# A change to a kernel

A Trainium2 kernel in raw Bass. Each change is traced through the code before it is run; then its result is given, and at the end why.

## The inputs

From the reference program:

~~~python
kernel_name = 'mk_adj_ffn_d1_adj_r2_c0cf47'
_drawn_inputs = setup_inputs
def setup_inputs(seed: int=0):
    np.random.seed(seed)
    _w = jnp.asarray
    def _rec_inputs():
        import jax
        import jax.numpy as jnp
        _gk = jax.random.key(seed)
        x = 7.22e-05 + 1 * jax.random.normal(jax.random.fold_in(_gk, 1), (64, 128, 512), jnp.float32)
        _a = jax.random.bernoulli(jax.random.fold_in(_gk, 2), 0.125, (64, 128, 128))
        _a = jnp.logical_or(_a, jnp.swapaxes(_a, -1, -2))
        _a = jnp.logical_or(_a, jnp.eye(128, dtype=bool))
        _af = _a.astype(jnp.float32)
        _af = _af * jax.random.uniform(jax.random.fold_in(_gk, 3), (64, 128, 128), jnp.float32, 0.05, 4.42607)
        adj = _af
        return (x, adj)
    x, adj = _rec_inputs()
    def _L0_gnn_setup():
        import jax, jax.numpy as jnp
        import numpy as np
        NUM_HEADS = 16
        key = jax.random.key(seed)
        ks = jax.random.split(key, 7)
        B, N, D = (16, 256, 512)
        return {'x': jax.random.normal(ks[0], (B, N, D), dtype=jnp.float32), 'spatial_encoding': jax.random.normal(ks[1], (B, N, N), dtype=jnp.float32), 'edge_encoding': jax.random.normal(ks[2], (B, N, N), dtype=jnp.float32), 'Wq': jax.random.normal(ks[3], (D, D), dtype=jnp.float32) * D ** (-0.5), 'Wk': jax.random.normal(ks[4], (D, D), dtype=jnp.float32) * D ** (-0.5), 'Wv': jax.random.normal(ks[5], (D, D), dtype=jnp.float32) * D ** (-0.5), 'Wo': jax.random.normal(ks[6], (D, D), dtype=jnp.float32) * D ** (-0.5)}
    _L0_gnn_all = _L0_gnn_setup()
    _L0_gnn_in = {k: v for k, v in _L0_gnn_all.items() if k in ('Wq', 'Wk', 'Wv', 'Wo')}
    del _L0_gnn_all
    def _L0_ffn_setup():
        import jax, jax.numpy as jnp
        import numpy as np
        B, S, D, E, K = (4, 1024, 512, 8, 2)
        EPS, W_THRES, TEMP = (0.0001, 0.1, 1.0)
        key = jax.random.key(seed)
        k1, k2, k3, k4, k5 = jax.random.split(key, 5)
        x = jax.random.normal(k1, (B, S, D), dtype=jnp.float32)
        gate_W = jax.random.normal(k2, (D, E), dtype=jnp.float32) * 0.02
        gate_b = jnp.zeros((E,), dtype=jnp.float32)
        expert_W = jax.random.normal(k3, (E, D, D), dtype=jnp.float32) * 0.02
        expert_b = jnp.zeros((E, D), dtype=jnp.float32)
        return {'x': x, 'gate_W': gate_W, 'gate_b': gate_b, 'expert_W': expert_W, 'expert_b': expert_b}
    _L0_ffn_all = _L0_ffn_setup()
    _L0_ffn_in = {k: v for k, v in _L0_ffn_all.items() if k in ('gate_W', 'gate_b', 'expert_W', 'expert_b')}
    del _L0_ffn_all
    return {'x': x, 'adj': adj, 'L0_gnn_Wq': _L0_gnn_in['Wq'], 'L0_gnn_Wk': _L0_gnn_in['Wk'], 'L0_gnn_Wv': _L0_gnn_in['Wv'], 'L0_gnn_Wo': _L0_gnn_in['Wo'], 'L0_ffn_gate_W': _L0_ffn_in['gate_W'], 'L0_ffn_gate_b': _L0_ffn_in['gate_b'], 'L0_ffn_expert_W': _L0_ffn_in['expert_W'], 'L0_ffn_expert_b': _L0_ffn_in['expert_b']}
def setup_inputs(seed=0):
    import zlib
    import numpy as np
    out = dict(_drawn_inputs(seed))
    spreads = {'L0_ffn_gate_b': (0.0, 0.1), 'L0_ffn_expert_b': (0.0, 0.1)}
    factors = {}
    for name, (base, spread) in spreads.items():
        noise = np.random.default_rng([zlib.crc32(name.encode()), seed]).standard_normal(out[name].shape)
        drawn = base * np.exp(spread * noise) if base else spread * noise
        out[name] = jnp.asarray(drawn.astype(out[name].dtype))
    for name, factor in factors.items():
        out[name] = (out[name] * factor).astype(out[name].dtype)
    return out
~~~

## The kernel

This version passes the check below. Parts that the changes do not touch are left out, as marked.

~~~python
import numpy as np
import concourse.bass as bass
from concourse import mybir
from contextlib import ExitStack
P = 128
B = 64
D = 512
DC = D // P
H = 16
HD = D // H
HC = P // HD
E = 8
K = 2
# ... lines 14 to 18 left out
T = B * P
# ... lines 20 to 23 left out
W = D + 1 + E
RING = 3
DUMMY = (1 + E - 1) * P
C_ID, C_SEL, C_REV, C_BASE, C_ROW, C_TRI = 0, P, P + E, P + E + 2 * E, P + 2 * E + 2 * E, P + 4 * E + 1
C_MULT = C_TRI + P
C_TILE = C_MULT + B
C_DEP = C_TILE + TILES
C_TOK = C_DEP + TILES
C_DUM = C_TOK + B
C_ALL = C_DUM + E
# ... lines 34 to 47 left out
def build(nc, x, adj, WqT, WkT, WvT, WoT, gate_W, gate_b, expert_W, expert_b, consts, out):
    f32, f32r, bf16, i32 = mybir.dt.float32, mybir.dt.float32r, mybir.dt.bfloat16, mybir.dt.int32
    ALU, ACT, AX = mybir.AluOpType, mybir.ActivationFunctionType, mybir.AxisListType
    x_lists = nc.dram_tensor("x_lists", [ROWS, W], f32, kind="Internal").ap()
    kq_parts = nc.dram_tensor("kq_parts", [2, 4, 2, P, D], f32, kind="Internal").ap()
    e_parts = nc.dram_tensor("e_parts", [2, E * DC, P, D], f32, kind="Internal").ap()
    top = ExitStack()
    with top:
# ... lines 56 to 59 left out
        def sem(name):
            return top.enter_context(nc.semaphore(name))
        def sems(name, n):
            return [sem(f"{name}{i}") for i in range(n)]
        const = sb(top, "const", [P, C_ALL])
        ident = const[:, C_ID:C_ID + P]
        fill = sb(top, "fill", [P, 2, E])
# ... lines 67 to 73 stand in the diff
def phase_a(nc, v):
    f32, f32r, bf16, i32 = v["f32"], v["f32r"], v["bf16"], v["i32"]
# ... lines 76 to 82 stand in the diff
    with mem:
        def sb(name, shape, dt=f32):
            return v["sb"](mem, name, shape, dt)
        def pb(name):
            return v["pb"](mem, name, [P, 512], f32)
        w_hi = {n: sb(f"w{n}_hi", [P, DC, D], f32r) for n in "kqvo"}
        w_lo = {n: sb(f"w{n}_lo", [P, DC, D], f32r) for n in "kqvo"}
        gate_w = sb("gate_w", [P, DC, HD])
        gate_bias = sb("gate_bias", [P, E])
        tri = sb("tri", [P, P], bf16)
        ones = sb("ones", [P, P], bf16)
        half = sb("half", [P, 2])
        xin = sb("xin", [P, 4, D])
        xres = sb("xres", [P, 2, D])
        bias = sb("bias", [P, 4, P])
# ... lines 98 to 103 left out
        vv = sb("vv", [P, 4, D])
        prob = sb("prob", [P, 2, DC, HC, P])
# ... lines 106 to 110 left out
        xn2 = sb("xn2", [P, 4, W])
# ... lines 112 to 118 left out
        mask = sb("mask", [P, K, 2, E])
        mask_sum = sb("mask_sum", [P, 3, E], bf16)
        m1, m2, kmax, den, e2 = (sb(n, [P, 2]) for n in ("m1", "m2", "kmax", "den", "e2"))
        wgt = sb("wgt", [P, K, 2])
        wtot = sb("wtot", [P, 2])
        place = sb("place", [P, 2, E])
        place_k = sb("place_k", [P, K, 2, E])
        posf = sb("posf", [P, K, 2])
        pos = sb("pos", [P, 2, K, 2], i32)
        comb_k = sb("comb_k", [P, K, 2, E])
        spare_end = sb("spare_end", [P, E - 1, 1 + E])
        e_stage = sb("e_stage", [P, D])
        e_hi = sb("e_hi", [P, D], f32r)
        e_lo = sb("e_lo", [P, D], f32r)
        ps_s = [pb("ps_s0"), pb("ps_s1")]
        ps_t = pb("ps_t")
        ps_o = pb("ps_o")
        ps_p = [pb("ps_p0"), pb("ps_p1")]
# ... lines 137 to 145 stand in the diff
        kd_out, qd_out = sem("kd_out"), sem("qd_out")
        qs_in, ks_in = sems("qs_in", 2), sems("ks_in", 2)
        spare_out, padded, tab_step = sem("spare_out"), sem("padded"), sem("tab_step")
        e_in, e_hi_done, e_lo_done, e_out = sem("e_in"), sem("e_hi_done"), sem("e_lo_done"), sem("e_out")
        bias_done = sem("bias_done")
        stats1, mean1, rstd1_step, xn_done = sem("stats1"), sem("mean1"), sem("rstd1_step"), sem("xn_done")
        stats2, mean2, rstd2_step, xn2_done = sem("stats2"), sem("mean2"), sem("rstd2_step"), sem("xn2_done")
        K_full, Q_full, V_full, O_full = sem("K_full"), sem("Q_full"), sem("V_full"), sem("O_full")
        X_full, X2_full = sem("X_full"), sem("X2_full")
        xT_hi_done, xT_lo_done = sem("xT_hi_done"), sem("xT_lo_done")
        k_hi_done, k_lo_done, q_hi_done, q_lo_done = sem("k_hi_done"), sem("k_lo_done"), sem("q_hi_done"), sem("q_lo_done")
        v_done = sem("v_done")
        s_full, s_read, absmax_done, exp_done = sem("s_full"), sem("s_read"), sem("absmax_done"), sem("exp_done")
        rinv_step, prob_done = sem("rinv_step"), sem("prob_done")
        pT_full, pT_done, pv_done = sem("pT_full"), sem("pT_done"), sem("pv_done")
        oT_done, oT_hi_done, oT_lo_done = sem("oT_done"), sem("oT_hi_done"), sem("oT_lo_done")
        x1_done, xn2T_done = sem("x1_done"), sem("xn2T_done")
        gate_full, gT_done, gsum_full, gexp_done = sem("gate_full"), sem("gT_done"), sem("gsum_full"), sem("gexp_done")
        route_step, place_full, place_step = sem("route_step"), sem("place_full"), sem("place_step")
        scattered = sems("scattered", 4)
        half_done = sem("half_done")
        pool_held = sem("pool_held")
        dve_held, sp_held = sem("dve_held"), sem("sp_held")
        FIRST, LAST = -6, B + 7
        ok = lambda b: 0 <= b < B
        okp = lambda p: 0 <= p < B // 2
        def big(t, c):
            p = t // 2
            kind, n, part = ([("K", p + 1, 0), ("K", p + 1, 1), ("Q", p + 1, 0), ("Q", p + 1, 1)],
                             [("O", t - 3, 0), ("V", p + 1, 0), ("O", t - 2, 0), ("V", p + 1, 1)])[t % 2][c]
            return (kind, n, part) if (ok(n) if kind == "O" else okp(n)) else None
        def small(t, c):
            if t % 2 and c in (1, 2):
                return ("X", t // 2 + 2, c - 1) if okp(t // 2 + 2) else None
            if t % 2 == 0 and c % 2 == 0:
                return ("X2", t - 4 + c // 2, 0) if ok(t - 4 + c // 2) else None
            return None
        def emptied(unit):
            kind, n, part = unit
            if kind == "O":
                return x1_done, n + 1
            if kind == "X2":
                return xn2T_done, n + 1
            return {"K": k_lo_done, "Q": q_lo_done, "V": v_done, "X": xT_lo_done}[kind], 2 * n + part + 1
        def before_in(of, every, t, c):
            s = 4 * t + c - every
            while s >= 4 * FIRST:
                if unit := of(s // 4, s % 4):
                    return unit
                s -= every
            return None
# ... lines 197 to 213 stand in the diff
            def keep(p, tiles, first, done):
                for i, part in enumerate(tiles):
                    sp.dma_start(kq_parts[p % 2, first + i].rearrange("g p x -> p g x"),
                                 part[:, :, :, :].rearrange("p g c t -> p g (c t)").bitcast(f32)).then_inc(done, 16)
            def stack(tile, parts, b, done):
                if b >= 2:
                    hold(s_full, 4 * (b - 2) + 4)
                for i, part in enumerate(parts):
                    sp.dma_start(tile[HD * i:HD * i + HD, b % 2, :, :, :].rearrange("p h c t -> p h (c t)").bitcast(f32),
                                 kq_parts[b // 2 % 2, part, b % 2].rearrange("(h p) x -> p h x", h=HC)).then_inc(done[b % 2], 16)
            def keep_k(p):
                hold(k_lo_done, 2 * p + 2)
                if p >= 2:
                    for r in range(2):
                        hold(ks_in[r], STACK * (p - 1))
                keep(p, (kT_hi, kT_lo), 0, kd_out)
            def keep_q(p):
                hold(q_lo_done, 2 * p + 2)
                if p >= 2:
                    for r in range(2):
                        hold(qs_in[r], STACK * (p - 1))
                keep(p, (qT_hi, qT_lo), 2, qd_out)
            def stack_k(b):
                hold(kd_out, 32 * (b // 2) + 32)
                stack(ks, (0, 1, 0), b, ks_in)
            def stack_q(b):
                hold(qd_out, 32 * (b // 2) + 32)
                stack(qs, (2, 2, 3), b, qs_in)
            def store(b):
                hold(x1_done, b + 1)
                sp.dma_start(out[P * b:P * b + P, :], xres[:, b % 2, :]).then_inc(x1_out[b % 2], 16)
            def residual_in(b):
                if b >= 2:
# ... lines 247 to 270 stand in the diff
                        keep_q((t + 1) // 2)
                    if ok(t - 3):
                        store(t - 3)
                    if ok(t + 1):
                        stack_q(t + 1)
                else:
                    if ok(t - 3):
                        store(t - 3)
                    if ok(t - 2):
                        residual_in(t - 2)
                    p = (t - 6) // 2
                    if okp(p):
                        hold(e_lo_done, p + 1)
                        for i, part in enumerate((e_hi, e_lo)):
                            sp.dma_start(e_parts[i, p], part[:, :].bitcast(f32)).then_inc(e_out, 16)
                    p = (t - 4) // 2
                    if okp(p):
                        sp.dma_start(e_stage[:, :], v["expert_W"].rearrange("e d f -> (e d) f")[P * p:P * p + P, :]).then_inc(e_in, 16)
                    if ok(t - 1):
                        residual_in(t - 1)
                    if ok(t + 2):
                        keep_k((t + 2) // 2)
            sp.wait_ge(fill_done, 1)
            sp.wait_ge(spare_out, 48)
            for e in range(E):
                end = sp.value_load(ends[0:1, e:e + 1], min_val=0, max_val=ROWS - P)
                sp.dma_start(x_lists[bass.ds(end, P), :], zero_tile[:, :]).then_inc(padded, 16)
            sp.wait_ge(padded, 16 * E)
            sp.wait_ge(e_out, 32 * E * DC)
            for r in range(2):
                sp.wait_ge(x1_out[r], 16 * (B // 2))
        @block.tensor
        def _(pe):
# ... lines 304 to 311 left out
            def transposes(t, c):
# ... lines 313 to 315 left out
                kind, n, part = unit
                if kind == "X":
# ... lines 318 to 321 left out
                for i in range(DC):
                    if kind == "X":
                        cc, r = 2 * part + i // 2, i % 2
                        in_ = xin[:, 2 * (n % 2) + r, P * cc:P * cc + P]
# ... lines 326 to 328 left out
                last.then_inc(X_full if kind == "X" else X2_full, 1)
            def project(t, c):
                unit = big(t, c)
                if not unit:
                    return
                kind, n, part = unit
                bank, r = ps_p[c % 2], n % 2
# ... lines 336 to 349 stand in the diff
                        last = three(bank[:, :], xT_hi[:, r, i, own], xT_lo[:, r, i, own], w_hi["v"][:, i, :], w_lo["v"][:, i, :], i == 0, i == DC - 1)
                    last.then_inc(V_full, 1)
# ... lines 352 to 361 stand in the diff
                            last = three(bank[:, 2 * P * oc:2 * P * oc + 2 * P], w_hi[w][:, i, o:o + P], w_lo[w][:, i, o:o + P],
                                         xT_hi[:, r, i, :], xT_lo[:, r, i, :], i == 0, i == DC - 1)
                    last.then_inc(K_full if kind == "K" else Q_full, 1)
            def scores(b, c):
# ... lines 366 to 369 left out
                if n >= 2:
                    pe.wait_ge(s_read, n - 1)
# ... lines 372 to 374 left out
            def transpose_probs(b, c):
# ... lines 376 to 379 left out
                for h in range(HC):
                    last = nc.tensor.transpose(ps_t[:, P * h:P * h + P], prob[:, b % 2, c, h, :], ident)
                last.then_inc(pT_full, 1)
            def times_v(b, c):
# ... lines 384 to 386 left out
                    pe.wait_ge(v_done, b + 1)
                    if b >= 1:
                        pe.wait_ge(oT_done, b)
                for h in range(HC):
# ... lines 391 to 397 stand in the diff
                        scores(t, c)
                    b, half = (t - 1, 0) if c else (t - 2, 2)
                    if c % 2 == 0 and ok(b):
                        times_v(b, half)
                        times_v(b, half + 1)
                    if ok(t - 1):
# ... lines 404 to 407 left out
                    if c == 3 and t % 2 == 0 and okp(p):
                        pe.wait_ge(xn2T_done, 2 * p + 2)
                        if p == 0:
                            pe.wait_ge(small_in, 32)
                        else:
                            pe.wait_ge(place_step, PLACE * (p - 1) + 1)
                        for cc in range(DC):
                            last = mm(ps_g[HD * cc:HD * cc + HD, 0:2 * P], gate_w[:, cc, :], xn2T[:, cc, :], start=True, stop=True)
                        last.then_inc(gate_full, 1)
# ... lines 417 to 422 stand in the diff
                    p = (t - 6) // 2
                    if c == 0 and t % 2 == 0 and okp(p):
                        pe.wait_ge(route_step, ROUTE * p + 15)
                        if p == 0:
                            pe.wait_ge(consts_done, 3)
                        mm(G_P, tri[:, :], mask_sum[:, :, :].rearrange("p a e -> p (a e)"), start=True, stop=False)
                        mm(G_P[:, E:3 * E], ones[:, :], mask_sum[:, 0:2, :].rearrange("p a e -> p (a e)"), start=False, stop=False)
# ... lines 430 to 447 stand in the diff
            def read_projection(t, c):
                unit = big(t, c)
                if not unit or unit[0] == "O":
                    return
                kind, n, part = unit
                bank = ps_p[c % 2]
                if kind == "K":
                    act.wait_ge(K_full, 2 * n + part + 1)
                    if n >= 1:
                        act.wait_ge(kd_out, 32 * n)
                    to, of = halves(kT_hi, part, bank)
                    nc.scalar.activation(to, of, ACT.Copy).then_inc(k_hi_done, 1)
                elif kind == "Q":
                    act.wait_ge(Q_full, 2 * n + part + 1)
                    if n >= 1:
                        act.wait_ge(qd_out, 32 * n)
                    to, of = halves(qT_hi, part, bank)
                    nc.scalar.activation(to, of, ACT.Copy, scale=SCALE).then_inc(q_hi_done, 1)
                else:
                    act.wait_ge(V_full, 2 * n + part + 1)
                    if n >= 2:
                        act.wait_ge(pv_done, DC * (2 * (n - 2) + part) + DC)
                    nc.scalar.activation(vv[:, 2 * (n % 2) + part, :], bank[:, :], ACT.Copy).then_inc(v_done, 1)
            def read_transposes(t, c):
# ... lines 472 to 474 left out
                kind, n, part = unit
                if kind == "X":
                    act.wait_ge(X_full, 2 * n + part + 1)
                    if n >= 2:
                        act.wait_ge(V_full, 2 * (n - 2) + 2)
                    nc.scalar.activation(xT_hi[:, n % 2, 2 * part:2 * part + 2, :].rearrange("p c t -> p (c t)"), ps_m[:, :], ACT.Copy).then_inc(xT_hi_done, 1)
                else:
# ... lines 482 to 484 left out
                    nc.scalar.activation(xn2T[:, :, P * (n % 2):P * (n % 2) + P], ps_m[:, :].rearrange("p (c t) -> p c t", c=DC), ACT.Copy).then_inc(xn2T_done, 1)
            def exponentials(b, c):
# ... lines 487 to 490 left out
                for h in range(HC):
                    i = HC * c + h
                    last = nc.scalar.activation(prob[:, r, c, h, :], prob[:, r, c, h, :], ACT.Exp, bias=nmax[:, r, i:i + 1],
                                                scale=-1.0, accum_out=rsum[:, r, i:i + 1])
                last.then_inc(exp_done, 1)
            def first_norm(b):
                k = b % 4
                act.wait_ge(rstd1_step, RSTD * (b // 2) + RSTD)
                nc.scalar.activation(xin[:, k, :], xin[:, k, :], ACT.Identity, bias=off1[:, k:k + 1], scale=rstd1[:, k:k + 1]).then_inc(xn_done, 1)
            def second_norm(b):
# ... lines 501 to 504 left out
                nc.scalar.activation(xn2[:, k, 0:D], xres[:, b % 2, :], ACT.Identity, bias=off2[:, k:k + 1], scale=rstd2[:, k:k + 1]).then_inc(xn2_done, 1)
            for t in range(FIRST, LAST + 1):
                for c in range(DC):
# ... lines 508 to 512 left out
                    if c == 0 and ok(b):
# ... lines 514 to 516 left out
                        nc.scalar.activation(oT[:, :, :].rearrange("p c t -> p (c t)"), ps_o[:, :], ACT.Copy).then_inc(oT_done, 1)
                    if c == (1 if odd_turn(t) else 0) and ok(b):
# ... lines 519 to 521 left out
                        nc.scalar.activation(oT_hi[:, :, :], oT[:, :, :], ACT.Copy).then_inc(oT_hi_done, 1)
                    if ok(t - 1):
# ... lines 524 to 526 left out
                            act.wait_ge(pv_done, n - 1)
                        nc.scalar.activation(pT[:, c % 2].rearrange("p h t -> p (h t)"), ps_t[:, :], ACT.Copy).then_inc(pT_done, 1)
                    read_transposes(t, c)
                    b = t - 3
                    if c == (3 if odd_turn(t) else 1) and ok(b):
# ... lines 532 to 538 stand in the diff
                    p = (t - 4) // 2
                    if c == 3 and t % 2 and okp(p):
                        act.wait_ge(e_in, 16 * p + 16)
                        if p >= 1:
                            act.wait_ge(e_out, 32 * p)
                        nc.scalar.activation(e_hi[:, :], e_stage[:, :], ACT.Copy).then_inc(e_hi_done, 1)
                    p = (t - 5) // 2
                    if c == 0 and t % 2 and okp(p):
                        act.wait_ge(gate_full, p + 1)
                        if p >= 1:
                            act.wait_ge(gsum_full, p)
                        nc.scalar.activation(gT[:, :], G_T, ACT.Copy).then_inc(gT_done, 1)
# ... lines 551 to 566 stand in the diff
            nc.vector.memset(gate_w[:, :, :], 0.0).then_inc(zeroed, 1)
# ... lines 568 to 583 stand in the diff
            def low_part(t, c):
                unit = big(t, c)
                if not unit or unit[0] not in "KQ":
                    return
                kind, n, part = unit
                lo, hi, hi_done, done = (kT_lo, kT_hi, k_hi_done, k_lo_done) if kind == "K" else (qT_lo, qT_hi, q_hi_done, q_lo_done)
                of = ps_p[c % 2][:, :].rearrange("p (c g t) -> p c g t", c=2, g=2)
                dve.wait_ge(hi_done, 2 * n + part + 1)
                for g in range(2):
                    to, less = (w[:, g, 2 * part:2 * part + 2, :] for w in (lo, hi))
                    if kind == "K":
                        last = tt(to, of[:, :, g, :], less.bitcast(f32), ALU.subtract)
                    else:
                        last = nc.vector.scalar_tensor_tensor(out=to, in0=of[:, :, g, :], scalar=SCALE, in1=less.bitcast(f32),
                                                              op0=ALU.mult, op1=ALU.subtract)
                last.then_inc(done, 1)
            def low_part_of_x(t, c):
# ... lines 601 to 603 left out
                _, n, part = unit
                of = lambda w: w[:, n % 2, 2 * part:2 * part + 2, :].rearrange("p c t -> p (c t)")
                dve.wait_ge(xT_hi_done, 2 * n + part + 1)
                tt(of(xT_lo), ps_m[:, :], of(xT_hi).bitcast(f32), ALU.subtract).then_inc(xT_lo_done, 1)
            def attention_max(b, c):
                n, r = DC * b + c, b % 2
# ... lines 610 to 616 stand in the diff
                for h in range(HC):
                    i = HC * c + h
                    last = nc.vector.tensor_tensor_reduce(out=prob[:, r, c, h, :], in0=ps_s[c % 2][:, P * h:P * h + P], in1=bias[:, b % 4, :],
                                                          scale=-1.0, scalar=BIG, op0=ALU.add, op1=ALU.min, accum_out=nmax[:, r, i:i + 1])
                last.then_inc(s_read, 1)
                dve.wait_ge(s_read, n + 1)
                nc.vector.tensor_reduce(amax[:, r, HC * c:HC * c + HC], prob[:, r, c, :, :], axis=AX.X, op=ALU.max,
                                        apply_absolute_value=True).then_inc(absmax_done, 1)
            def first_stats(b):
                k = b % 4
                dve.wait_ge(x_in[k], 16 * (b // 4) + 16)
                nc.vector.bn_stats(st1[:, k, :], xin[:, k, :]).then_inc(stats1, 1)
                hold(stats1, b + 1)
                nc.vector.bn_aggr(mv1[:, k, :], st1[:, k, :]).then_inc(mean1, 1)
            def inverse_sums(b, half):
                r, heads = b % 2, slice(H // 2 * half, H // 2 * half + H // 2)
# ... lines 633 to 639 left out
            def residual(b):
# ... lines 641 to 646 left out
                hold(stats2, b + 1)
                nc.vector.bn_aggr(mv2[:, k, :], st2[:, k, :]).then_inc(mean2, 1)
            wide = lambda w: w[:, :].unsqueeze(2).to_broadcast([P, 2, E])
            rev = const[:, C_REV:C_REV + 2 * E].rearrange("p (a e) -> p a e", a=2)
            def gate_scores(p):
# ... lines 652 to 657 left out
                link(tt(score[:, :, :], G_S.rearrange("p (a e) -> p a e", a=2), gate_bias[:, :].unsqueeze(1).to_broadcast([P, 2, E]), ALU.add))
# ... lines 659 to 680 left out
            def weigh(p):
# ... lines 682 to 695 left out
                link(nc.vector.scalar_tensor_tensor(out=wgt[:, :, :], in0=wgt[:, :, :], scalar=1.0 / K, in1=wtot[:, :].unsqueeze(1).to_broadcast([P, K, 2]),
                                                    op0=ALU.mult, op1=ALU.mult))
                link(tt(comb_k[:, :, :, :], mask[:, :, :, :], wgt[:, :, :].unsqueeze(3).to_broadcast([P, K, 2, E]), ALU.mult))
# ... lines 699 to 702 left out
                tt(xn2[:, k:k + 2, D + 1:W], comb_k[:, 0], comb_k[:, 1], ALU.add)
                link(nc.vector.tensor_copy(xn2[:, k:k + 2, D], const[:, C_TOK + 2 * p:C_TOK + 2 * p + 2]))
            def find_places(p):
# ... lines 706 to 711 left out
                old, new = fill[:, r, :], fill[:, 1 - r, :]
                places = G_P.rearrange("p (a e) -> p a e", a=3)
                dve.wait_ge(place_full, p + 1)
                tt(place[:, :, :], places[:, 0:2, :], old.unsqueeze(1).to_broadcast([P, 2, E]), ALU.add)
                link(tt(new, places[:, 2, :], old, ALU.add))
                for k in range(K):
# ... lines 718 to 724 left out
            for t in range(FIRST, LAST + 1):
                odd = t % 2
                for c in range(DC):
                    if ok(t):
# ... lines 729 to 733 left out
                    if c == 0 and ok(t - 1):
                        inverse_sums(t - 1, 1)
                    if c == 2 and ok(t):
                        inverse_sums(t, 0)
                    low_part_of_x(t, c)
                    if odd and c == 1 and ok(t - 3):
# ... lines 740 to 751 stand in the diff
                    if not odd and okp(p):
                        if c == 1:
                            weigh(p)
                        if c == 2:
                            find_places(p)
                    p = (t - 5) // 2
                    if odd and okp(p):
# ... lines 759 to 763 left out
            nc.vector.tensor_copy(ends[:, :], fill[0:1, 0, :]).then_inc(fill_done, 1)
            dve.wait_ge(pT_full, DC * B)
            free = prob[0:1].rearrange("p a c h m -> p (a c h m)")
# ... lines 767 to 774 left out
            across = lambda t: t[:, :].unsqueeze(1).to_broadcast([1, TILES, E])
            link(nc.vector.memset(one[:, :], 1.0))
            link(tt(n_e[:, :], fill[0:1, 0, :], const[0:1, C_BASE:C_BASE + E], ALU.subtract))
            link(tt(more[:, :, :], n_e[:, :].unsqueeze(2).to_broadcast([1, E, B]),
                    const[0:1, C_MULT:C_MULT + B].unsqueeze(1).to_broadcast([1, E, B]), ALU.is_gt))
# ... lines 780 to 782 left out
            link(tt(passed[:, :, :], const[0:1, C_TILE:C_TILE + TILES].unsqueeze(2).to_broadcast([1, TILES, E]), across(past), ALU.is_ge))
# ... lines 784 to 788 left out
            link(tt(tab_f[:, 2, :], tab_f[:, 2, :], const[0:1, C_DEP:C_DEP + TILES], ALU.add))
            ts(tab_f[:, 2, :], tab_f[:, 2, :], 16.0, None, ALU.mult)
            link(ts(tab_f[:, 0, :], tab_f[:, 0, :], float(E - 1), None, ALU.min))
            link(nc.vector.scalar_tensor_tensor(out=tab_f[:, 1, :], in0=const[0:1, C_TILE:C_TILE + TILES], scalar=float(P), in1=tab_f[:, 1, :],
# ... lines 793 to 795 left out
        def _(pool):
# ... lines 797 to 799 left out
            def hold(semaphore, value):
                pool.wait_ge(semaphore, value)
                pool.sem_inc(pool_held, 1)
            def rstd(step_sem, base, var, nwt, out_, nmu, off, mean_in, var_in, n):
# ... lines 804 to 811 left out
                for i, op in enumerate(ops):
                    op().then_inc(step_sem, 1)
                    if i < len(ops) - 1:
                        hold(step_sem, base + i + 2)
            def second_rstd(b):
                k = b % 4
                hold(mean2, b + 1)
                if b >= 4:
                    hold(xn2_done, b - 3)
                own = slice(k, k + 1)
                rstd(rstd2_step, RSTD * b, var2[:, own], nwt2[:, own], rstd2[:, own], nmu2[:, own], off2[:, own], mv2[:, k, 0:1], mv2[:, k, 1:2], 1)
            def first_rstd(p):
                k = 2 * (p % 2)
                hold(mean1, 2 * p + 2)
                if p >= 2:
                    hold(xn_done, 2 * p - 2)
                own = slice(k, k + 2)
                rstd(rstd1_step, RSTD * p, var1[:, own], nwt1[:, own], rstd1[:, own], nmu1[:, own], off1[:, own], mv1[:, own, 0], mv1[:, own, 1], 2)
            def normalise(b, half):
                r = b % 2
                hold(rinv_step, 4 * b + 2 * half + 2)
                for q in (2 * half, 2 * half + 1):
                    tt(prob[:, r, q], prob[:, r, q], rinv[:, r, HC * q:HC * q + HC].unsqueeze(2).to_broadcast([P, HC, P]), ALU.mult)\
                        .then_inc(prob_done, 1)
            def scatter(p, a):
                r = p % 2
                if a == 0:
                    hold(place_step, PLACE * p + PLACE)
                    hold(route_step, ROUTE * p + ROUTE)
# ... lines 841 to 849 stand in the diff
                        normalise(t - 1, 1)
                    if c == 2 and odd and ok(t - 3):
                        second_rstd(t - 3)
                    if c == 2 and ok(t):
                        normalise(t, 0)
                    b = t - 2
                    if c == (1 if odd else 0) and ok(b):
                        hold(oT_hi_done, b + 1)
                        if b >= 1:
                            hold(O_full, b)
                        tt(oT_lo[:, :, :], oT[:, :, :], oT_hi[:, :, :].bitcast(f32), ALU.subtract).then_inc(oT_lo_done, 1)
                    b = t + 1
                    if c == 1 and ok(b):
                        k = b % 4
                        hold(bias_in[k], 16 * (b // 4) + 16)
                        tt(bias[:, k, :], bias[:, k, :], bias[:, k, :], ALU.add).then_inc(bias_done, 1)
                    p = (t - 4) // 2
                    if c == 3 and odd and okp(p):
                        hold(e_hi_done, p + 1)
                        tt(e_lo[:, :], e_stage[:, :], e_hi[:, :].bitcast(f32), ALU.subtract).then_inc(e_lo_done, 1)
                    p = (t + 4) // 2
                    if c == 1 and not odd and okp(p):
# ... lines 872 to 878 left out
def phase_b(nc, v):
    f32, f32r, i32 = v["f32"], v["f32r"], v["i32"]
    ALU, ACT, AX = v["ALU"], v["ACT"], v["AX"]
    sem, sems = v["sem"], v["sems"]
    const, ident, fill, ends, zero_tile, tab = v["const"], v["ident"], v["fill"], v["ends"], v["zero_tile"], v["tab"]
# ... lines 884 to 887 left out
    with mem:
        def sb(name, shape, dt=f32):
            return v["sb"](mem, name, shape, dt)
        we_hi = sb("we_hi", [P, E * DC * D], f32r)
        we_lo = sb("we_lo", [P, E * DC * D], f32r)
        e_bias = sb("e_bias", [P, E * D])
# ... lines 894 to 901 left out
        ebias_in, parts_in = sem("ebias_in"), sems("parts_in", E)
        experts_in = sem("experts_in")
        xg_in, added = sems("xg_in", N), sems("added", R)
        xgT_full, xgT_hi_done, xgT_lo_done = sem("xgT_full"), sem("xgT_hi_done"), sem("xgT_lo_done")
        y_full, y_step = sem("y_full"), sem("y_step")
        meta_done, poolb_held = sem("meta_done"), sem("poolb_held")
# ... lines 908 to 914 left out
        def _(sp):
            for e in range(E):
                for i, w in enumerate((we_hi, we_lo)):
                    sp.dma_start(w[:, e * DC * D:(e + 1) * DC * D].bitcast(f32).rearrange("p (c f) -> p c f", c=DC),
                                 e_parts[i, DC * e:DC * e + DC].rearrange("c p f -> p c f")).then_inc(parts_in[e], 16)
                    if e or i:
                        sp.wait_ge(parts_in[e], 16 * i + 16)
                sp.sem_inc(experts_in, 1)
                if e == 0:
                    sp.dma_start(e_bias[:, :], v["expert_b"].rearrange("(a e) f -> a (e f)", a=1).to_broadcast([P, E * D])).then_inc(ebias_in, 16)
# ... lines 925 to 953 left out
        def _(act):
            def body(g):
                for j in range(N):
                    t = tile(g, j + 1)
                    if t.valid:
# ... lines 959 to 962 left out
                        nc.scalar.activation(xgT_hi[:, r].rearrange("p c t -> p (c t)"), ps_x[r][:, :], ACT.Copy).then_inc(xgT_hi_done, 1)
# ... lines 964 to 972 left out
        def _(dve):
            tt, ts = nc.vector.tensor_tensor, nc.vector.tensor_scalar
            def body(g):
                for j in range(N):
                    t = tile(g, j + 1)
                    if t.valid:
                        r = t.ring(R)
                        dve.wait_ge(xgT_hi_done, t.count(1, 1))
                        tt(xgT_lo[:, r].rearrange("p c t -> p (c t)"), ps_x[r][:, :], xgT_hi[:, r].rearrange("p c t -> p (c t)").bitcast(f32),
                           ALU.subtract).then_inc(xgT_lo_done, 1)
                    t = tile(g, j - 1)
                    if t.valid:
# ... lines 985 to 991 left out
                        tt(yt[:, r, :], ps_y[r][:, :], e_bias[:, bass.ds(e * D, D)], ALU.add).then_inc(y_step, 1)
# ... lines 993 to 997 left out
        def _(pool):
            def hold(semaphore, value):
                pool.wait_ge(semaphore, value)
                pool.sem_inc(poolb_held, 1)
            def body(g):
                for j in range(N):
                    t = tile(g, j + 1)
                    if t.valid:
# ... lines 1006 to 1009 left out
                        nc.gpsimd.tensor_copy(token[:, m, :], xg[:, m, D:D + 1]).then_inc(meta_done, 1)
                        nc.gpsimd.tensor_copy(comb[:, E * m:E * m + E], xg[:, m, D + 1:W]).then_inc(meta_done, 1)
# ... lines 1012 to 1059 left out
~~~

## The check

Each version is built for the chip and then run in the instruction-level simulator with its race detector on. The run must end, and the outputs must be finite and agree with the reference within bounds. A version can fail by a data race, a semaphore race, a deadlock, NaN or inf, wrong values, a read of memory that it has not written, or a refusal by the build. The simulator fills memory that was never written with NaN and refuses most reads of bytes that still belong to an earlier tile.

## Change 1, to the kernel above

~~~diff
--- before.py
+++ after.py
@@ -67,7 +67,7 @@
         ends = sb(top, "ends", [1, E], i32)
         tab = sb(top, "tab", [1, 3, TILES], i32)
         zero_tile = sb(top, "zero_tile", [P, W])
-        const_in = sem("const_in")
+        const_in, ident_in = sem("const_in"), sem("ident_in")
         fill_done = sem("fill_done")
         phase_a(nc, locals())
         phase_b(nc, locals())
@@ -76,7 +76,7 @@
     ALU, ACT, AX = v["ALU"], v["ACT"], v["AX"]
     sem, sems = v["sem"], v["sems"]
     const, ident, fill, ends, zero_tile, tab = v["const"], v["ident"], v["fill"], v["ends"], v["zero_tile"], v["tab"]
-    const_in, fill_done = v["const_in"], v["fill_done"]
+    const_in, ident_in, fill_done = v["const_in"], v["ident_in"], v["fill_done"]
     x, adj, x_lists, e_parts, out = v["x"], v["adj"], v["x_lists"], v["e_parts"], v["out"]
     kq_parts = v["kq_parts"]
     mem = ExitStack()
@@ -137,9 +137,10 @@
         ps_m = pb("ps_m")
         ps_g = pb("ps_g")
         G_T, G_S, G_P = ps_g[:, 0:2 * P], ps_g[:, 2 * P:2 * P + 2 * E], ps_g[:, 3 * P:3 * P + 3 * E]
-        stage_in = sems("stage_in", 2)
+        stage_in = {n: sem(f"stage_in_{n}") for n in "kqvo"}
         small_in = sem("small_in")
-        w_hi_done, w_lo_done = sem("w_hi_done"), sem("w_lo_done")
+        w_hi_done = {n: sem(f"w{n}_hi_done") for n in "kqvo"}
+        w_lo_done = {n: sem(f"w{n}_lo_done") for n in "kqvo"}
         zeroed, consts_done = sem("zeroed"), sem("consts_done")
         x_in, bias_in = sems("x_in", 4), sems("bias_in", 4)
         xres_in, x1_out = sems("xres_in", 2), sems("x1_out", 2)
@@ -197,17 +198,15 @@
         odd_turn = lambda t: t % 2 == 1
         wide = {n: w.rearrange("(c p) o -> p c o", p=P) for n, w in
                 (("k", v["WkT"]), ("q", v["WqT"]), ("v", v["WvT"]), ("o", v["WoT"]))}
-        def stage(i):
-            return prob[:, i % 2].rearrange("p c h m -> p c (h m)")
+        def stage(n):
+            return vv[:, :, :] if n == "v" else prob[:, 1 if n == "q" else 0].rearrange("p c h m -> p c (h m)")
+        HALF = [slice(0, D // 2), slice(D // 2, D)]
+        SPLITS = {"k": 2, "q": 1, "v": 1, "o": 1}
         RSTD, ROUTE, PLACE = 8, 24, 4
         STACK = 16 * 3
         block = mem.enter_context(nc.Block())
         @block.sync
         def _(sp):
-            sp.dma_start(const[:, :], v["consts"]).then_inc(const_in, 16)
-            sp.wait_ge(zeroed, 1)
-            sp.dma_start(gate_w[:, :, 0:E], v["gate_W"].rearrange("(c p) e -> p c e", p=P)).then_inc(small_in, 16)
-            sp.dma_start(gate_bias[:, :], v["gate_b"].rearrange("(a e) -> a e", a=1).to_broadcast([P, E])).then_inc(small_in, 16)
             def hold(semaphore, value):
                 sp.wait_ge(semaphore, value)
                 sp.sem_inc(sp_held, 1)
@@ -247,24 +246,48 @@
                     hold(xn2_done, b - 1)
                     hold(x1_out[b % 2], 16 * (b // 2))
                 sp.dma_start(xres[:, b % 2, :], x[b]).then_inc(xres_in[b % 2], 16)
-            for t in range(FIRST, LAST + 1):
+            def rows_in(b):
+                if b >= 4:
+                    hold(X_full, 2 * (b // 2) - 2)
+                sp.dma_start(xin[:, b % 4, :], x[b]).then_inc(x_in[b % 4], 16)
+            def adjacency_in(b):
+                if b >= 4:
+                    hold(s_read, 4 * (b - 4) + 4)
+                sp.dma_start(bias[:, b % 4, :], adj[b]).then_inc(bias_in[b % 4], 16)
+            rows_in(0)
+            rows_in(1)
+            sp.dma_start(const[:, C_ID:C_ID + P], v["consts"][:, C_ID:C_ID + P]).then_inc(ident_in, 16)
+            for o in HALF:
+                sp.dma_start(stage("k")[:, :, o], wide["k"][:, :, o]).then_inc(stage_in["k"], 16)
+            sp.dma_start(const[:, P:C_ALL], v["consts"][:, P:C_ALL]).then_inc(const_in, 16)
+            sp.dma_start(stage("q"), wide["q"]).then_inc(stage_in["q"], 16)
+            sp.dma_start(stage("v"), wide["v"]).then_inc(stage_in["v"], 16)
+            rows_in(2)
+            rows_in(3)
+            sp.wait_ge(zeroed, 1)
+            sp.dma_start(gate_w[:, :, 0:E], v["gate_W"].rearrange("(c p) e -> p c e", p=P)).then_inc(small_in, 16)
+            sp.dma_start(gate_bias[:, :], v["gate_b"].rearrange("(a e) -> a e", a=1).to_broadcast([P, E])).then_inc(small_in, 16)
+            adjacency_in(0)
+            adjacency_in(1)
+            hold(w_lo_done["k"], SPLITS["k"])
+            sp.dma_start(stage("o"), wide["o"]).then_inc(stage_in["o"], 16)
+            rows_in(4)
+            rows_in(5)
+            keep_k(0)
+            stack_k(0)
+            keep_q(0)
+            stack_q(0)
+            stack_k(1)
+            stack_q(1)
+            for t in range(0, LAST + 1):
                 odd = t % 2
-                if not odd and ok(t + 1):
+                if not odd and t and ok(t + 1):
                     stack_k(t + 1)
                     stack_q(t + 1)
-                b = t + 6
-                if ok(b):
-                    if b >= 4:
-                        hold(X_full, 2 * (b // 2) - 2)
-                    sp.dma_start(xin[:, b % 4, :], x[b]).then_inc(x_in[b % 4], 16)
-                if t == FIRST + 1:
-                    for i, n in ((0, "k"), (1, "q")):
-                        sp.dma_start(stage(i), wide[n]).then_inc(stage_in[i % 2], 16)
-                b = t + 2
-                if ok(b):
-                    if b >= 4:
-                        hold(s_read, 4 * (b - 4) + 4)
-                    sp.dma_start(bias[:, b % 4, :], adj[b]).then_inc(bias_in[b % 4], 16)
+                if ok(t + 6):
+                    rows_in(t + 6)
+                if ok(t + 2):
+                    adjacency_in(t + 2)
                 if odd:
                     if ok(t + 1):
                         stack_k(t + 1)
@@ -336,14 +359,14 @@
                 if kind == "O":
                     pe.wait_ge(oT_lo_done, n + 1)
                     if n == 0:
-                        pe.wait_ge(w_lo_done, 4)
+                        pe.wait_ge(w_lo_done["o"], SPLITS["o"])
                     wait_bank(before_in(big, 2, t, c))
                     for i in range(DC):
                         last = three(bank[:, :], oT_hi[:, i, :], oT_lo[:, i, :], w_hi["o"][:, i, :], w_lo["o"][:, i, :], i == 0, i == DC - 1)
                     last.then_inc(O_full, 1)
                 elif kind == "V":
                     if n == 0:
-                        pe.wait_ge(w_lo_done, 3)
+                        pe.wait_ge(w_lo_done["v"], SPLITS["v"])
                     wait_bank(before_in(big, 2, t, c))
                     own = slice(P * part, P * part + P)
                     for i in range(DC):
@@ -352,10 +375,10 @@
                 else:
                     if kind == "K":
                         pe.wait_ge(xT_lo_done, 2 * n + 2)
+                    w = kind.lower()
                     if n == 0:
-                        pe.wait_ge(w_lo_done, 1 if kind == "K" else 2)
+                        pe.wait_ge(w_lo_done[w], part + 1 if kind == "K" else SPLITS[w])
                     wait_bank(before_in(big, 2, t, c))
-                    w = kind.lower()
                     for oc in range(2):
                         o = P * (2 * part + oc)
                         for i in range(DC):
@@ -391,7 +414,7 @@
                     last = mm(ps_o[HD * h:HD * h + HD, P * c:P * c + P], vv[:, b % 4, HD * (HC * c + h):HD * (HC * c + h) + HD],
                               pT[:, c % 2, h, :], start=True, stop=True)
                 last.then_inc(pv_done, 1)
-            pe.wait_ge(const_in, 16)
+            pe.wait_ge(ident_in, 16)
             for t in range(FIRST, LAST + 1):
                 for c in range(DC):
                     if ok(t):
@@ -417,6 +440,8 @@
                     p = (t - 5) // 2
                     if c == 1 and t % 2 and okp(p):
                         pe.wait_ge(gT_done, p + 1)
+                        if p == 0:
+                            pe.wait_ge(const_in, 16)
                         for r in range(2):
                             last = mm(G_S[:, E * r:E * r + E], gT[:, P * r:P * r + P], const[:, C_SEL:C_SEL + E], start=True, stop=True)
                         last.then_inc(gsum_full, 1)
@@ -430,18 +455,19 @@
                         mm(G_P[:, 2 * E:3 * E], ones[:, :], mask_sum[:, 0, :], start=False, stop=True).then_inc(place_full, 1)
         @block.scalar
         def _(act):
-            def matrix_hi(i, n):
-                act.wait_ge(stage_in[i % 2], 16 * (i // 2) + 16)
-                nc.scalar.activation(w_hi[n][:, :, :], stage(i), ACT.Copy).then_inc(w_hi_done, 1)
-            def rows_for_nobody():
-                act.wait_ge(zeroed, 2)
-                act.wait_ge(consts_done, 6)
+            def matrix_hi(n, part=0):
+                act.wait_ge(stage_in[n], 16 * part + 16)
+                o = HALF[part] if SPLITS[n] == 2 else slice(0, D)
+                nc.scalar.activation(w_hi[n][:, :, o], stage(n)[:, :, o], ACT.Copy).then_inc(w_hi_done[n], 1)
+            def rows_for_nobody(part):
                 spare = x_lists[E * LIST:ROWS, :].rearrange("(n p) d -> p n d", p=P)
-                act.dma_start(spare[:, :, 0:D], zero_tile[:, 0:D].unsqueeze(1).to_broadcast([P, E - 1, D])).then_inc(spare_out, 16)
-                act.dma_start(spare[:, :, D:W], spare_end[:, :, :]).then_inc(spare_out, 16)
-                act.dma_start(out[T:T + DUMMY, :].rearrange("(n p) d -> p n d", p=P), zero_tile[:, 0:D].unsqueeze(1).to_broadcast([P, E, D])).then_inc(spare_out, 16)
-            matrix_hi(0, "k")
-            matrix_hi(1, "q")
+                if part == 0:
+                    act.wait_ge(zeroed, 2)
+                    act.wait_ge(consts_done, 6)
+                    act.dma_start(spare[:, :, 0:D], zero_tile[:, 0:D].unsqueeze(1).to_broadcast([P, E - 1, D])).then_inc(spare_out, 16)
+                    act.dma_start(spare[:, :, D:W], spare_end[:, :, :]).then_inc(spare_out, 16)
+                else:
+                    act.dma_start(out[T:T + DUMMY, :].rearrange("(n p) d -> p n d", p=P), zero_tile[:, 0:D].unsqueeze(1).to_broadcast([P, E, D])).then_inc(spare_out, 16)
             def halves(tile, part, bank):
                 return (tile[:, :, 2 * part:2 * part + 2, :].rearrange("p g c t -> p c g t"),
                         bank[:, :].rearrange("p (c g t) -> p c g t", c=2, g=2))
@@ -532,7 +558,8 @@
                         second_norm(b)
                     if ok(t):
                         if t == 0 and c == 0:
-                            act.wait_ge(w_lo_done, 4)
+                            act.wait_ge(w_lo_done["q"], SPLITS["q"])
+                            act.wait_ge(w_lo_done["o"], SPLITS["o"])
                         exponentials(t, c)
                     if t % 2 == 0 and c >= 2 and ok(t + 2 + c):
                         first_norm(t + 2 + c)
@@ -551,16 +578,16 @@
                     if c == 3 and t % 2 and okp(p):
                         act.wait_ge(route_step, ROUTE * p + 4)
                         nc.scalar.activation(eexp[:, :, :], dlt[:, :, :], ACT.Exp).then_inc(gexp_done, 1)
-                    if t == -3 and c == 0:
-                        for i, n in ((2, "v"), (3, "o")):
-                            act.wait_ge(w_lo_done, i - 1)
-                            act.dma_start(stage(i), wide[n]).then_inc(stage_in[i % 2], 16)
-                    if t == -3 and c == 3:
-                        matrix_hi(2, "v")
-                    if t == -2 and c == 0:
-                        matrix_hi(3, "o")
+                    if t == -3 and c == 1:
+                        matrix_hi("k", 0)
+                    if t == -3 and c == 2:
+                        matrix_hi("k", 1)
+                        matrix_hi("q")
+                        matrix_hi("v")
                     if t == -1 and c == 0:
-                        rows_for_nobody()
+                        matrix_hi("o")
+                    if c == 1 and t in (9, 15):
+                        rows_for_nobody(0 if t == 9 else 1)
         @block.vector
         def _(dve):
             tt, ts = nc.vector.tensor_tensor, nc.vector.tensor_scalar
@@ -568,16 +595,18 @@
             nc.vector.memset(zero_tile[:, :], 0.0).then_inc(zeroed, 1)
             nc.vector.memset(mask_sum[:, :, :], 0.0).then_inc(consts_done, 1)
             nc.vector.memset(ones[:, :], 1.0).then_inc(consts_done, 1)
-            dve.wait_ge(const_in, 16)
-            nc.vector.tensor_copy(tri[:, :], const[:, C_TRI:C_TRI + P]).then_inc(consts_done, 1)
-            nc.vector.tensor_copy(fill[:, 0, :], const[:, C_BASE:C_BASE + E]).then_inc(consts_done, 1)
-            nc.vector.memset(spare_end[:, :, 1:1 + E], 0.0).then_inc(consts_done, 1)
-            nc.vector.tensor_copy(spare_end[:, :, 0], const[:, C_DUM + 1:C_DUM + E]).then_inc(consts_done, 1)
-            dve.wait_ge(zeroed, 2)
-            nc.vector.tensor_copy(zero_tile[:, D:D + 1], const[:, C_DUM:C_DUM + 1]).then_inc(consts_done, 1)
-            def matrix_lo(i, n):
-                dve.wait_ge(w_hi_done, i + 1)
-                tt(w_lo[n][:, :, :], stage(i), w_hi[n][:, :, :].bitcast(f32), ALU.subtract).then_inc(w_lo_done, 1)
+            def constants_out():
+                dve.wait_ge(const_in, 16)
+                nc.vector.tensor_copy(tri[:, :], const[:, C_TRI:C_TRI + P]).then_inc(consts_done, 1)
+                nc.vector.tensor_copy(fill[:, 0, :], const[:, C_BASE:C_BASE + E]).then_inc(consts_done, 1)
+                nc.vector.memset(spare_end[:, :, 1:1 + E], 0.0).then_inc(consts_done, 1)
+                nc.vector.tensor_copy(spare_end[:, :, 0], const[:, C_DUM + 1:C_DUM + E]).then_inc(consts_done, 1)
+                dve.wait_ge(zeroed, 2)
+                nc.vector.tensor_copy(zero_tile[:, D:D + 1], const[:, C_DUM:C_DUM + 1]).then_inc(consts_done, 1)
+            def matrix_lo(n, part=0):
+                dve.wait_ge(w_hi_done[n], part + 1)
+                o = HALF[part] if SPLITS[n] == 2 else slice(0, D)
+                tt(w_lo[n][:, :, o], stage(n)[:, :, o], w_hi[n][:, :, o].bitcast(f32), ALU.subtract).then_inc(w_lo_done[n], 1)
             def hold(semaphore, value):
                 dve.wait_ge(semaphore, value)
                 dve.sem_inc(dve_held, 1)
@@ -610,7 +639,7 @@
                 if c == 0:
                     dve.wait_ge(bias_done, b + 1)
                     if b == 0:
-                        dve.wait_ge(w_lo_done, 4)
+                        dve.wait_ge(w_lo_done["o"], SPLITS["o"])
                 if b >= 2:
                     dve.wait_ge(pT_full, n - 2 * DC + 1)
                 hold(s_full, n + 1)
@@ -740,12 +769,15 @@
                         residual(t - 3)
                     if odd and c == 3 and ok(t - 2):
                         residual(t - 2)
-                    if t == -3 and c == 0:
-                        matrix_lo(0, "k")
-                        matrix_lo(1, "q")
+                    if t == -3 and c == 1:
+                        matrix_lo("k", 0)
+                    if t == -3 and c == 2:
+                        matrix_lo("k", 1)
+                        matrix_lo("q")
                     if t == -2 and c == 0:
-                        matrix_lo(2, "v")
-                        matrix_lo(3, "o")
+                        constants_out()
+                    if t == -1 and c == 2:
+                        matrix_lo("o")
                     if odd and c >= 2 and ok(t + 3 + c):
                         first_stats(t + 3 + c)
                     p = (t - 6) // 2
@@ -841,9 +873,14 @@
                 for k in range(K):
                     pool.indirect_dma_start(out=x_lists, out_offset=bass.IndirectOffsetOnAxis(ap=pos[:, r, k, a:a + 1], axis=0),
                                             in_=xn2[:, 2 * r + a, :], in_offset=None).then_inc(scattered[2 * r + a], 16)
+            def values_lo():
+                hold(w_hi_done["v"], 1)
+                tt(w_lo["v"][:, :, :], stage("v"), w_hi["v"][:, :, :].bitcast(f32), ALU.subtract).then_inc(w_lo_done["v"], 1)
             for t in range(FIRST, LAST + 1):
                 odd = t % 2
                 for c in range(DC):
+                    if t == -3 and c == 0:
+                        values_lo()
                     if c == 0 and not odd and ok(t - 3):
                         second_rstd(t - 3)
                     if c == 0 and ok(t - 1):
~~~

### Trace

1. The diff in order, no judgement:
- New semaphore `ident_in`, unpacked in phase A.
- `stage_in`, `w_hi_done` and `w_lo_done` become dicts over k, q, v, o.
- `stage(n)`: v uses `vv`, q uses `prob[:, 1]`, k and o use `prob[:, 0]`. `HALF` and `SPLITS` (k is 2) are added.
- SP: the constants load is split at column P, k is loaded in two halves, a prologue replaces turns -6 to -1, and the loop starts at 0.
- PE: waits name the matrix, K waits `part + 1`, `ident_in` is waited first, and `const_in` at the first gate sum.
- ACT: `matrix_hi(n, part)` moves to turns -3 and -1, and `rows_for_nobody` to turns 9 and 15.
- DVE: `constants_out` moves to turn -2, `matrix_lo` is per matrix, and the first max waits for o.
- Pool: `values_lo` at turn -3.

2. Constants. PE reads `ident` after `pe.wait_ge(ident_in, 16)`, whose only increment is the DMA of columns 0 to 127. The other columns come under `const_in`. PE's `C_SEL` read at t = 5 waits for 16. DVE reads `C_TRI`, `C_BASE` and `C_DUM` inside `constants_out` after its own wait, and the visible `C_REV` and `C_TOK` reads come at later turns. `consts_done` still reaches 3 at `tri` (mask_sum 1, ones 2, tri 3) and 6 at `spare_end[:, :, 0]`. PE first waits for 3 at t = 6, ACT for 6 at t = 9. These reads have producers.

3. Does `vv` as the v stage collide with V values? It is [128, 4, 512] fp32, the shape of `wide["v"]`. ACT reads it in `matrix_hi("v")` after `stage_in["v"]` = 16. Pool reads it after `hold(w_hi_done["v"], 1)`. The first overwrite is V unit 0 at t = -1, and it waits for `V_full`. PE raises that only after `w_lo_done["v"]` = 1, which Pool's subtraction increments on completion. This chain covers both readers. Pool touches only SBUF here.

4. Is `prob[:, 0]` free for o? SP runs `hold(w_lo_done["k"], SPLITS["k"])`, which is 2. Each DVE half waited for its own `w_hi_done["k"]`, so ACT's and DVE's reads are over. The first max of b = 0 writes there after `w_lo_done["o"]` = 1, which follows ACT's `w_hi_done["o"]`. For q in `prob[:, 1]`, `matrix_lo("q")` waited for ACT, and DVE's own wait for `w_lo_done["o"]` before the b = 0 max covers that earlier read; the b = 1 max comes several turns later. ACT waits for q and o before its exponentials.

5. Do the SP prologue's trips match the removed ones? Old `b = t + 6` for t = -6 to -1 gives rows 0 to 5; the new code issues 0 to 5 and resumes at 6. Old `b = t + 2` gives adjacency 0 and 1; the loop resumes at 2. `rows_in(4)` and `rows_in(5)` both hold `X_full` = 2, met by X unit 0 at t = -3. `keep_k(0)`, `stack_k(0)`, `keep_q(0)`, `stack_q(0)` and the stacks of 1 are present. At t = 0 the guard `and t` avoids repeating stack 1. At a middle turn, t = 20, rows 26 and adjacency 22 follow stack 21 as before; the last turn, 71, has neither load.

6. Does the start-up wait in a circle? SP's first wait is `zeroed`, which DVE sets at the start. `hold(w_lo_done["k"], 2)` needs DVE at t = -3, c = 2. That needs ACT's two k halves, fed by loads already issued, and X unit 0, fed by rows 0 and 1. Pool stops in `values_lo` at t = -3 until ACT's `matrix_hi("v")`. ACT's earlier need of Pool is `rstd1_step` for rows 0 and 1, done at t = -4. DVE at t = -1, c = 2 waits for o: ACT makes it at t = -1, c = 0, and SP has issued its load. The statistics of rows 4 and 5 follow. No cycle appears.

7. K by halves. Part 0 uses `o = P * (2 * part + oc)`, so columns 0 to 255, and waits for `w_lo_done["k"]` = 1. Part 1 uses 256 to 511 and waits for 2. The increments of `w_hi_done["k"]` and `w_lo_done["k"]` come from one in-order engine each, so the partial counts on PE and DVE mean what they claim.

8. Is the same true of `stage_in["k"]`? SP writes `for o in HALF: sp.dma_start(stage("k")[:, :, o], ...).then_inc(stage_in["k"], 16)`. No wait stands between the two trips, so both loads are in flight on one semaphore. ACT's `act.wait_ge(stage_in[n], 16 * part + 16)` waits for 16 with part 0 and 32 with part 1. The Trainium skill's page "DMA: Bandwidth & Descriptors" says a DMA's count of 16 is assembled from separate SDMA engine completions. It also says two DMAs in flight on one semaphore can let an intermediate threshold pass before the first has landed. Concretely, nine engines finished with half 0 and seven with half 1 also give 16. ACT would then read `prob[:, 0]` columns 0 to 255 with some partitions unwritten.

9. Does another wait before that ACT instruction close it? ACT has passed `X_full` and `rstd1_step`, which derive from rows 0 and 1 and from `ident_in`. None derives from a k load. Being issued earlier on the SP queue gives no completion order either. The wait for 32 is sound, but it comes after the first read.

10. Is the same shape used elsewhere with a partial threshold? `small_in` is read at 32, `kd_out` at multiples of 32 per pair, `spare_out` at 48 and `padded` at 16 * E, all totals. `x_in` and `bias_in` have four members each, and a slot is reloaded only after a hold on its consumers. `stage_in["k"]` is the exception.

11. Remaining places. `rows_for_nobody` at t = 9 and 15 still gives 48 in all before SP's final wait. It writes rows from `E * LIST` on, while the scatter goes through `pos`; how `pos` is bounded is left out. The added semaphores are ten names net at most, and the listed phase A names stay under 100, against the 256 on the core, of which some are reserved. `w_lo["v"]` written by Pool as f32r has the same form as `oT_lo`.

12. Weighing. Buffer reuse, turn counts and the wait graph close. The remaining fault is ACT's wait for 16 on `stage_in["k"]`, which increments of two unordered DMAs can meet. It sits at t = -3, before any matmul product, and the missing order exists on every schedule. The uninitialised or racing read behind it is a consequence, so the semaphore race ranks first. The forecast is that the race detector will report a semaphore race. What doubt remains is whether the simulator treats same-queue loads as ordered.

Verdict before the run: it fails with a semaphore race (chance of passing: 20 in 100).

### Result

The version failed with a semaphore race.

~~~text
SemaphoreRace: Activation (I-13140) waits for semaphore $103 stage_in_k >= 16, which can be met by SP (I-55) (incremented it to 16) and also by SP (I-56) (incremented it to 32): on hardware the wait may pass after either.
~~~

## Trying a fix

Step 8 found this fault. I-55 and I-56 are SP's two k half loads; I-13140 is the first half's `matrix_hi("k", 0)`, waiting on `stage_in_k` for 16. Each half needs its own semaphore, which keeps both loads in flight; step 10 found no other partial count.

~~~diff
--- before.py
+++ after.py
@@ -138,5 +138,6 @@
         ps_g = pb("ps_g")
         G_T, G_S, G_P = ps_g[:, 0:2 * P], ps_g[:, 2 * P:2 * P + 2 * E], ps_g[:, 3 * P:3 * P + 3 * E]
-        stage_in = {n: sem(f"stage_in_{n}") for n in "kqvo"}
+        stage_in = {n: sem(f"stage_in_{n}") for n in "qvo"}
+        k_half_in = sems("k_half_in", 2)
         small_in = sem("small_in")
         w_hi_done = {n: sem(f"w{n}_hi_done") for n in "kqvo"}
@@ -258,6 +259,6 @@
             rows_in(1)
             sp.dma_start(const[:, C_ID:C_ID + P], v["consts"][:, C_ID:C_ID + P]).then_inc(ident_in, 16)
-            for o in HALF:
-                sp.dma_start(stage("k")[:, :, o], wide["k"][:, :, o]).then_inc(stage_in["k"], 16)
+            for part, o in enumerate(HALF):
+                sp.dma_start(stage("k")[:, :, o], wide["k"][:, :, o]).then_inc(k_half_in[part], 16)
             sp.dma_start(const[:, P:C_ALL], v["consts"][:, P:C_ALL]).then_inc(const_in, 16)
             sp.dma_start(stage("q"), wide["q"]).then_inc(stage_in["q"], 16)
@@ -457,5 +458,5 @@
         def _(act):
             def matrix_hi(n, part=0):
-                act.wait_ge(stage_in[n], 16 * part + 16)
+                act.wait_ge(k_half_in[part] if n == "k" else stage_in[n], 16)
                 o = HALF[part] if SPLITS[n] == 2 else slice(0, D)
                 nc.scalar.activation(w_hi[n][:, :, o], stage(n)[:, :, o], ACT.Copy).then_inc(w_hi_done[n], 1)
~~~

Each half load now raises its own member of `k_half_in` to 16, and `matrix_hi` waits for the member of the half it reads, so no other DMA can meet that wait. The q, v and o loads each raise their semaphore once and are still awaited at 16. One semaphore is added. The wait graph is unchanged; the remaining risk is a fault in the moved constants or in the reuse of `vv` and `prob` that the first report hid. Chance of passing: 84 in 100.

The patched version passed the check.

The pass confirms that one semaphore per half closes the reported race and that the forecast's feared second fault did not show in this check; the patched version was not run on a chip. The patch cures the fault with no added wait, keeps both k loads in flight and gives up nothing of the change but one more semaphore.

## Why change 1 failed

The deciding rule is the check's: with several DMAs on one semaphore, an increment that a wait did not count is safe only when it is ordered after the wait or after the increments that the wait counted. The second half's is ordered after neither. Before the change, the k and q loads had separate members of `stage_in`, and ACT reloaded each member only after a wait on `w_lo_done`, so this could not arise.

A chip would be exposed too: the Trainium skill's page "DMA: Bandwidth & Descriptors" reports stale partitions from this pattern on trn2. Here ACT could copy columns 0 to 255 before they have all landed, and wrong k weights would follow (not run).

The trace in hindsight. Steps 8 and 9 decided it: step 8 set the two loads against the wait for the first half, and step 9 ruled out an earlier wait of ACT that would have covered it.

The doubt left in step 12, whether the simulator treats loads on one queue as ordered, is settled: the check does not accept their issue order as completion order. The closings on buffer reuse and on the SP prologue are consistent with the pass of the patched version, which keeps those lines. Step 11 left the bound of `pos` open because the deciding lines are left out.

To carry over. When several DMAs raise one semaphore and a consumer waits for an intermediate multiple of 16, check that each later DMA's increment is ordered after that wait or after the increments that the wait counts, or that each DMA has its own semaphore; issue order on the queue does not identify which one has landed.
